# A change to a kernel

A Trainium2 kernel in raw Bass. Each change is traced through the code before it is run; then its result is given, and at the end why.

## The inputs

The reference program's inputs, by name, type and shape:

~~~text
L0_attn_x: float32 [16, 256, 128]
L0_attn_W_in: float32 [128, 512]
L0_attn_conv_w: float32 [4, 1, 256]
L0_attn_conv_b: float32 [256]
L0_attn_W_x: float32 [256, 96]
L0_attn_W_dt: float32 [64, 256]
L0_attn_b_dt: float32 [256]
L0_attn_A_log: float32 [256, 16]
L0_attn_D: float32 [256]
L0_attn_W_out: float32 [256, 128]
L0_ffn_gate_w: float32 [128, 64]
L0_ffn_gate_b: float32 [64]
L0_ffn_w1: float32 [64, 128, 512]
L0_ffn_b1: float32 [64, 512]
L0_ffn_w2: float32 [64, 512, 128]
L0_ffn_b2: float32 [64, 128]
~~~

## The kernel

This version passes the check below. Parts that the changes do not touch are left out, as marked.

~~~python
import concourse.bass as bass
from concourse import mybir
from contextlib import ExitStack
FP = mybir.dt.float32
BF = mybir.dt.bfloat16
HF = mybir.dt.float16
I32 = mybir.dt.int32
U32 = mybir.dt.uint32
ALU = mybir.AluOpType
ACT = mybir.ActivationFunctionType
P = 128
T = 4096
D = 128
NI = T // P
E = 64
CAP = 64
H = 512
HC = H // P
K = 3
PAIRS = E // 2
RING = 8
ROUNDS = PAIRS // RING
BS, SEQ = 16, 256
C2 = 2
NS = 16
DTR = 64
KC = 4
CH = 512
NQ = T // CH
EPS = 1e-5
SLOTS = 4
GS = NS // SLOTS
CW = P // SLOTS
NCG = C2 * P // CW
STEPS = 2 * NCG
RP = 7
PIECES = [(0, 4), (4, 8), (8, 16), (16, 24), (24, 32)]
OUT_PIECES = [(0, 8), (8, 16), (16, 24), (24, 28), (28, 32)]
PIECE = [next(q for q, (i0, i1) in enumerate(PIECES) if i0 <= 4 * g < i1) for g in range(8)]
class Sems:
    def __init__(self, ctx, nc, prefix):
        self._c, self._nc, self._p, self._d = ctx, nc, prefix, {}
    def again(self, use, totals):
        return Use(self, use, totals)
    def __call__(self, name):
        if name not in self._d:
            self._d[name] = self._c.enter_context(self._nc.semaphore(f"{self._p}_{name}"))
        return self._d[name]
class Use:
    def __init__(self, sems, use, totals):
        self._s, self._u, self._t = sems, use, totals
    def __call__(self, name):
        return self._s(name)
    def at(self, name, value):
        return self._s(name), self._u * self._t[name] + value
STAT_TOTALS = dict(stats=NI, meanvar=NI, rstd=6, root=1)
NEWTON = 13
LN_TOTALS = dict(normed=24, normed_act=8, transposed=8, xT=8)
MOE_TOTALS = dict(logits=5, m8=NI, ix8=NI, ixf=1, mdiff=1, gexp=1, gs=3, V=K, marks=2, mask=2, before=1, running=1,
# ... lines 60 to 62 left out
def macaron(nc, x_in, W_in, conv_w, conv_b, W_x, W_dt, b_dt, A_log, D_w, W_out,
            gate_w, gate_b, w1, b1, w2, b2, out):
    ctx = ExitStack()
    with ctx:
        def sb(name, shape, dt=FP):
            return ctx.enter_context(nc.sbuf_tensor(name, shape, dt))
        xn_dram = [nc.dram_tensor(f"xn_dram{f}", [T, D], FP).ap() for f in range(2)]
        y_dram = [nc.dram_tensor(f"y_dram{f}", [K * T, D], FP).ap() for f in range(2)]
        c_dram = nc.dram_tensor("c_dram", [NQ, NS, CH], FP).ap()
        dt_dram = nc.dram_tensor("dt_dram", [NQ, C2, P, CH], FP).ap()
        b2_dram = nc.dram_tensor("b2_dram", [3, E, D], BF).ap()
        X = sb("X", [P, NI, D])
        R1 = sb("R1", [P, 4096])
        R2 = sb("R2", [P, 4096])
        BIG = sb("BIG", [P, 32768])
# ... lines 78 to 92 left out
        BT = sb("BT", [P, 4, NS])
# ... lines 94 to 103 left out
        earlier = sb("earlier", [P, P], BF)
# ... lines 105 to 123 left out
        XN = R1[:, :].rearrange("p (i d) -> p i d", d=D)
        XT = R2[:, :]
# ... lines 126 to 130 left out
        V = R2[:, 0:3072].bitcast(BF).rearrange("p (k e i) -> p k e i", k=K, i=NI)
# ... lines 132 to 135 left out
        W = BIG[:, B0 + 2048:B0 + 5120].bitcast(HF).rearrange("p (k e i) -> p k e i", k=K, i=NI)
# ... lines 137 to 155 left out
        YK = BIG[:, 0:K * 4096].rearrange("p (k i d) -> p k i d", k=K, d=D)
# ... lines 157 to 160 left out
        HH = [BIG[:, 24576 + 1024 * u:25600 + 1024 * u].rearrange("p (h t) -> p h t", h=C2) for u in range(3)]
        SG = [BIG[:, 27648 + 1024 * u:28672 + 1024 * u].rearrange("p (h t) -> p h t", h=C2) for u in range(2)]
# ... lines 163 to 168 left out
        DT, DTU = [state_more[:, u, :].rearrange("p (h t) -> p h t", h=C2) for u in range(2)]
        dT = [small[:, 1024 * u:1024 * u + 1024].rearrange("p (k c) -> p k c", k=4) for u in range(2)]
        ps = ctx.enter_context(nc.psum_tensor("ps", [P, 8, 512], FP))
        L = ps[:, 0:5, :].rearrange("p g (k e) -> p (g k) e", e=E)[:, 4:4 + NI]
        G = Sems(ctx, nc, "g")
        M = Sems(ctx, nc, "m")
        moe_sems, ln_sems = Sems(ctx, nc, "e"), Sems(ctx, nc, "l")
        MST = M.again(0, STAT_TOTALS)
        F = [moe_sems.again(n, MOE_TOTALS) for n in range(2)]
        LNS = [ln_sems.again(n, LN_TOTALS) for n in range(2)]
        LST = [ln_sems.again(n, STAT_TOTALS) for n in range(2)]
# ... lines 180 to 182 left out
        def inverse_root(e, S, i0, i1, n):
            def step(instruction):
                nonlocal n
                n += 1
                instruction.then_inc(S("rstd"), 1)
                e.wait_ge(*S.at("rstd", n))
            v, y, z, r = rs[:, 0, i0:i1], rs[:, 1, i0:i1], rs[:, 2, i0:i1], rstd[:, i0:i1]
            step(nc.vector.tensor_scalar(v, mv[:, i0:i1, 1], EPS, None, ALU.add))
            step(nc.vector.tensor_single_scalar(z.bitcast(I32), v.bitcast(I32), 1, ALU.arith_shift_right))
            step(nc.vector.tensor_scalar(r.bitcast(I32), z.bitcast(I32), -1.0, float(0x5F3759DF), ALU.mult, ALU.add))
            for k in range(3):
                step(nc.vector.tensor_tensor(y, r, r, ALU.mult))
                step(nc.vector.scalar_tensor_tensor(out=z, in0=y, scalar=-0.5, in1=v, op0=ALU.mult, op1=ALU.mult))
                step(nc.vector.scalar_tensor_tensor(out=r, in0=z, scalar=1.5, in1=r, op0=ALU.add, op1=ALU.mult))
            step(nc.vector.scalar_tensor_tensor(out=nmr[:, i0:i1], in0=mv[:, i0:i1, 0], scalar=-1.0, in1=r,
                                                op0=ALU.mult, op1=ALU.mult))
        def root_vector(e, S, i0, i1, n, m):
            def step(instruction):
                nonlocal n
                n += 1
                instruction.then_inc(S("rstd"), 1)
                e.wait_ge(*S.at("rstd", n))
# ... lines 205 to 207 left out
            step(nc.vector.reciprocal(r, z))
            step(nc.vector.tensor_tensor(y, r, r, ALU.mult))
            step(nc.vector.scalar_tensor_tensor(out=z, in0=y, scalar=-0.5, in1=v, op0=ALU.mult, op1=ALU.mult))
            step(nc.vector.scalar_tensor_tensor(out=r, in0=z, scalar=1.5, in1=r, op0=ALU.add, op1=ALU.mult))
            step(nc.vector.scalar_tensor_tensor(out=nmr[:, i0:i1], in0=mv[:, i0:i1, 0], scalar=-1.0, in1=r,
                                                op0=ALU.mult, op1=ALU.mult))
        def root_scalar(e, S, i0, i1, n):
            e.wait_ge(*S.at("rstd", n + 1))
            nc.scalar.activation(rs[:, 2, i0:i1], rs[:, 0, i0:i1], ACT.Sqrt).then_inc(S("root"), 1)
        def ln_stats(e, S, g0, g1, before_stats=None):
            for g in range(g0, g1 + 1):
                for i in range(4 * g, 4 * g + 4) if g < g1 else ():
                    if before_stats:
                        before_stats(i)
                    nc.vector.bn_stats(st[:, i, :], X[:, i, :]).then_inc(S("stats"), 1)
                for i in range(4 * g - 4, 4 * g) if g > g0 else ():
                    e.wait_ge(*S.at("stats", i + 1))
                    nc.vector.bn_aggr(mv[:, i, :], st[:, i, :]).then_inc(S("meanvar"), 1)
        def ln_vector(e, S, g0, before_stats=None):
            ln_stats(e, S, g0, 8, before_stats)
            e.wait_ge(*S.at("meanvar", NI))
            root_vector(e, S, 0, NI, 0, 0)
        def ln_normalise(e, S):
            for i in range(NI):
                if i % 4 < 3:
                    nc.vector.tensor_scalar(XN[:, i, :], X[:, i, :], mv[:, i, 0:1], rstd[:, i:i + 1],
                                            ALU.subtract, ALU.mult).then_inc(S("normed"), 1)
        def ln_scalar(e, S, ST):
            root_scalar(e, ST, 0, NI, 0)
            e.wait_ge(*ST.at("rstd", STAT_TOTALS["rstd"]))
            for i in range(3, NI, 4):
                nc.scalar.activation(XN[:, i, :], X[:, i, :], ACT.Identity, bias=nmr[:, i:i + 1],
                                     scale=rstd[:, i:i + 1]).then_inc(S("normed_act"), 1)
        def ln_transpose(e, S, g):
            e.wait_ge(*S.at("normed", 3 * g + 3))
            e.wait_ge(*S.at("normed_act", g + 1))
            if g >= 3:
                e.wait_ge(*S.at("xT", g - 2))
            for k in range(4):
                last = nc.tensor.transpose(ps[:, 5 + g % 3, k * P:(k + 1) * P], XN[:, 4 * g + k, :], ident[:, :])
            last.then_inc(S("transposed"), 1)
        def ln_copy(e, S, g):
            e.wait_ge(*S.at("transposed", g + 1))
            src = ps[:, 5 + g % 3, :].rearrange("d (k p) -> d k p", k=4)
            dst = XT.rearrange("d (i p) -> d i p", i=NI)[:, 4 * g:4 * g + 4, :]
            nc.scalar.activation(dst, src, ACT.Copy).then_inc(S("xT"), 1)
        EARLY = (2, 3)
        def weights(name, f, r, s):
            if type(r) is int and r == ROUNDS - 1 and s in EARLY:
                b = RING + EARLY.index(s)
                return b, G(f"{name}_{b}"), 16 * (f + 1)
            loads = ROUNDS - (s in EARLY)
            return s, G(f"{name}_{s}"), 16 * (loads * f + r + 1) + (16 * (ROUNDS * f + r + 1) if name == "w2" else 0)
        def moe_sync(e, S, f):
            def load_w1(r, s):
                b, loaded, _ = weights("w1", f, r, s)
                e.dma_start(w1s[b], w1v[bass.ds(RING * r + s, 1)].rearrange("o d a h -> (o d) a h"))\
                    .then_inc(loaded, 16)
            def load_w2(r, s):
                b, loaded, _ = weights("w2", f, r, s)
                e.dma_start(wbuf[b][:, 1024:2048].rearrange("p (a h) -> p a h", a=2),
                            w2v[bass.ds(RING * r + s, 1)].rearrange("o p a h -> (o p) a h")).then_inc(loaded, 16)
            def load_b2(r, s):
                e.dma_start(b2s[s], b2v[bass.ds(RING * r + s, 1)].rearrange("o w a d -> (o w) a d")).then_inc(G(f"w2_{s}"), 16)
            def reload_w1(j, s, r):
                if not (type(r) is int and r == ROUNDS - 1 and s in EARLY):
                    e.wait_ge(*S.at("h_psum", j - RING + 1))
                    load_w1(r, s)
            def reload_w2(j, s, r):
                e.wait_ge(*S.at("y_psum", j - RING + 1))
                load_b2(r, s)
                if not (type(r) is int and r == ROUNDS - 1 and s in EARLY):
                    load_w2(r, s)
# ... lines 281 to 294 left out
            for k in range(K):
                e.dma_start(y_dram[f][k * T:(k + 1) * T, :].rearrange("(p i) d -> p i d", p=P),
                            zeros[:, :].unsqueeze(1).broadcast_to([P, 32, 128])).then_inc(S("zeroed"), 16)
            for s in range(2):
                reload_w1(RING + s, s, 1)
# ... lines 300 to 307 left out
        def moe_scalar(e, S, LS, f, between=None):
# ... lines 309 to 315 left out
            def xt_copy(j, s, r):
                e.wait_ge(*S.at("x_psum", j + 1))
                if not (type(j) is int and j < 2):
                    e.wait_ge(*S.at("h_psum", j - 1))
                nc.scalar.activation(xt[s % 2], ps[:, 7 * (s % 2), 0:P], ACT.Copy).then_inc(S("xt"), 1)
            def gelu(j, s, r):
                e.wait_ge(*S.at("hb", j + 1))
                if not (type(j) is int and j < 2):
                    e.wait_ge(*S.at("y_psum", j - 1))
                nc.scalar.activation(hT[s % 2].rearrange("p c n -> p (c n)"), hb[s % 2], ACT.Gelu)\
                    .then_inc(S("hT"), 1)
            def gate_diagonals(j, s, r):
                if f == 1 and s % 4 == 3:
                    return
                for k in range(K):
                    nc.scalar.activation(gdiag[k][:, bass.ds(P * j, P)], ident[:, :], ACT.Copy,
                                         scale=gate[:, bass.ds(j, 1), k]).then_inc(S("gdiag"), 1)
# ... lines 333 to 338 left out
        def pipeline(e, ring, rounds, stages, start=0):
            def one(r):
                for s in range(ring):
                    for lead, do in stages:
                        j, slot, rr = ring * r + s + lead, (s + lead) % ring, r + (s + lead) // ring
                        if type(r) is int and not 0 <= j < ring * rounds:
                            continue
                        do(j, slot, rr)
            one(start)
            with e.Fori(start + 1, rounds - 1) as r:
                one(r)
            one(rounds - 1)
        def moe_tensor(e, S, LS, f, between=None):
            def tiles(g):
                return range(max(0, 8 * g - 4), min(NI, 8 * g + 4))
            def logits(g):
                e.wait_ge(*LS.at("xT", min(8, 2 * g + 1)))
                for i in tiles(g):
                    last = nc.tensor.matmul(L[:, i, :], XT[:, i * P:i * P + P], gw[:, :],
                                            start=False, stop=(i == tiles(g)[-1]))
                last.then_inc(S("logits"), 1)
            def keep_clock(bank, count):
                for _ in range(count):
                    nc.tensor.matmul(ps[:, bank, :], ones[:, :], ones[:, :].unsqueeze(1).broadcast_to([P, 4, P]),
                                     start=True, stop=True)
            if f == 0:
                e.wait_ge(G("ones"), 3)
                keep_clock(5, 10)
                e.wait_ge(G("gwb"), 32)
            else:
                e.wait_ge(M("scanned"), STEPS * NQ)
                e.wait_ge(M("y"), 2 * NQ)
            for g in range(5):
                n = len(tiles(g))
                nc.tensor.matmul(L[:, tiles(g)[0]:tiles(g)[0] + n, :], one[:, :],
                                 gb[:, :].unsqueeze(1).broadcast_to([1, n, E]), start=True, stop=False)
            keep_clock(5, 6 if f == 0 else 12)
            if f == 1:
                e.wait_ge(M("x"), NQ)
# ... lines 378 to 419 left out
            def later(j):
                return not (type(j) is int and j < 2)
            def t_in(j, s, r):
                e.wait_ge(G(f"gathered{s}"), 16 * (ROUNDS * f + r + 1))
                if later(j):
                    e.wait_ge(*S.at("xt", j - 1))
                nc.tensor.transpose(ps[:, 7 * (s % 2), 0:P], xg[s], ident[:, :]).then_inc(S("x_psum"), 1)
            def mm1(j, s, r):
                e.wait_ge(*S.at("xt", j + 1))
                b, loaded, count = weights("w1", f, r, s)
                e.wait_ge(loaded, count)
                if later(j):
                    e.wait_ge(*S.at("hs", j - 1))
                for a in range(2):
                    last = nc.tensor.matmul(ps[a * CAP:(a + 1) * CAP, 1 + s % 2, :], xt[s % 2][:, a * CAP:(a + 1) * CAP],
                                            w1s[b][:, a, :], start=True, stop=True)
                last.then_inc(S("h_psum"), 1)
            def ht(j, s, r):
                e.wait_ge(*S.at("hs", j + 1))
                if later(j):
                    e.wait_ge(*S.at("hb", j - 1))
                for c in range(HC):
                    last = nc.tensor.transpose(ps[:, 3 + s % 2, c * P:(c + 1) * P],
                                               hs[s % 2].rearrange("n (p c) -> n c p", c=HC)[:, c, :], ident[:, :])
                last.then_inc(S("ht_psum"), 1)
# ... lines 445 to 471 left out
        def gate_sums(e, S, f, g, part=None):
            tiles = 4 if f == 0 else 3
            if g == 0:
                e.wait_ge(*S.at("gdiag", K * (NI if f == 0 else NI // 4 * 3)))
                e.wait_ge(*S.at("yo", PAIRS))
            e.wait_ge(G(f"yk{PIECE[g]}"), 16 * K * (f + 1))
            if g >= 4:
                e.wait_ge(*S.at("x", g - 3))
            for i in (0, 1, 2, 3)[2 * part if part else 0:tiles if part != 0 else 2]:
                for k in range(K):
                    last = nc.tensor.matmul(ps[:, g % 4, i * P:(i + 1) * P],
# ... lines 483 to 486 left out
        def moe_vector(e, S, LS, f, before_stats=None):
            ln_vector(e, LST[f], 0 if f == 0 else 3, before_stats)
            ln_normalise(e, LS)
            for g in range(6):
                for i in range(max(0, 8 * g - 12), min(NI, 8 * g - 4)):
                    e.wait_ge(*S.at("m8", i + 1))
                    nc.vector.max_index(ix8[:, i, :], m8[:, i, :], L[:, i, :]).then_inc(S("ix8"), 1)
                for i in range(max(0, 8 * g - 4), min(NI, 8 * g + 4)):
                    e.wait_ge(*S.at("logits", g + 1))
                    nc.vector.max(m8[:, i, :], L[:, i, :]).then_inc(S("m8"), 1)
            e.wait_ge(*S.at("ix8", NI))
            nc.vector.tensor_copy(ixb[:, :, :].rearrange("p k (j q) -> p j q k", j=4),
                                  ix8[:, :, 0:K].rearrange("p (q j) k -> p j q k", j=4)).then_inc(S("ixf"), 1)
            nc.vector.tensor_tensor(gate[:, :, :], m8[:, :, 0:K], m8[:, :, 0:1].broadcast_to([P, NI, K]),
                                    ALU.subtract).then_inc(S("mdiff"), 1)
            e.wait_ge(*S.at("ixf", 1))
            e.wait_ge(G("code"), 3 + f)
            for k in range(K):
                nc.vector.tensor_tensor(V[:, k], iotaE, ixb[:, k, :].unsqueeze(1).broadcast_to([P, E, NI]),
                                        ALU.is_equal).then_inc(S("V"), 1)
            for k in range(1, K):
                e.wait_ge(*S.at("V", k + 1))
                if k > 1:
                    e.wait_ge(*S.at("marks", k - 1))
                nc.vector.tensor_tensor(marks, V[:, 0] if k == 1 else marks, V[:, k], ALU.add)\
                    .then_inc(S("marks"), 1)
            for k in range(K):
                nc.vector.tensor_tensor(W[:, k], V[:, k], number[:, :].unsqueeze(1).broadcast_to([P, E, NI]),
                                        ALU.mult).then_inc(S("W"), 1)
            e.wait_ge(*S.at("before", 1))
            e.wait_ge(*S.at("mask", 2))
            nc.vector.tensor_tensor_scan(running.rearrange("p e q -> p (e q)"), mask.rearrange("p e q -> p (e q)"),
                                         ps[:, 7, :], 0.0, ALU.mult, ALU.add).then_inc(S("running"), 1)
            e.wait_ge(*S.at("running", 1))
            prefix_j = prefix.rearrange("p e (j q) -> p j e q", j=4)
# ... lines 522 to 528 left out
            e.wait_ge(*S.at("prefix", 4))
            nc.vector.tensor_tensor(picked, V, prefix.unsqueeze(1).broadcast_to([P, K, E, NI]), ALU.mult)\
                .then_inc(S("picked"), 1)
            half = E // 2
# ... lines 533 to 538 left out
            for k in range(K):
                nc.vector.tensor_tensor(place[k], iotaE, picked[:, k, 0:1, :].broadcast_to([P, CAP, NI]),
                                        ALU.is_equal).then_inc(S("place"), 1)
            e.wait_ge(*S.at("gexp", 1))
# ... lines 543 to 546 left out
            nc.vector.scalar_tensor_tensor(out=gate[:, :, :], in0=gate[:, :, :], scalar=0.5,
                                           in1=gsum[:, :].unsqueeze(2).broadcast_to([P, NI, K]),
                                           op0=ALU.mult, op1=ALU.mult).then_inc(S("gs"), 1)
            sums = ps[:, 6, 0:K * E].rearrange("p (k e) -> p k e", k=K)
            e.wait_ge(*S.at("halves", 1))
            e.wait_ge(G("later_by"), 2 * K)
            nc.vector.scalar_tensor_tensor(out=codes, in0=sums, scalar=0.0, in1=later_by[:, :, :],
                                           op0=ALU.is_gt, op1=ALU.mult).then_inc(S("gathered_codes"), 1)
            e.wait_ge(*S.at("gathered_codes", 1))
            nc.vector.tensor_tensor(codes, sums, codes, ALU.add).then_inc(S("gathered_codes"), 1)
# ... lines 557 to 569 left out
            nc.vector.tensor_tensor(tok_idx[:, :], part[:, 0, :], part[:, 1, :], ALU.add).then_inc(S("decode"), 1)
            nc.vector.tensor_scalar(empty, whole, 0.0, float(2 * K * T), ALU.is_equal, ALU.mult).then_inc(S("decode"), 1)
            nc.vector.tensor_scalar(ci[:, :], ci[:, :], 12, 12, ALU.arith_shift_right, ALU.logical_shift_left)\
                .then_inc(S("decode"), 1)
# ... lines 574 to 577 left out
            def later(j):
                return not (type(j) is int and j < 2)
            def h_copy(j, s, r):
                e.wait_ge(*S.at("h_psum", j + 1))
                if later(j):
                    e.wait_ge(*S.at("ht_psum", j - 1))
                nc.vector.tensor_copy(hs[s % 2], ps[:, 1 + s % 2, :]).then_inc(S("hs"), 1)
            def bias1(j, s, r):
                e.wait_ge(*S.at("ht_psum", j + 1))
                if later(j):
                    e.wait_ge(*S.at("hT", j - 1))
                bias = b1T[:, bass.ds(2 * HC * j, 2 * HC)].unsqueeze(2).broadcast_to([P, 2 * HC, CAP])
                nc.vector.tensor_tensor(hb[s % 2].rearrange("p (c n) -> p c n", n=CAP),
                                        ps[:, 3 + s % 2, :].rearrange("p (c n) -> p c n", n=CAP), bias,
                                        ALU.add).then_inc(S("hb"), 1)
            def y_copy(j, s, r):
                e.wait_ge(*S.at("y_psum", j + 1))
                if f or not (type(r) is int and r == 0):
                    e.wait_ge(G(f"scattered{s}"), 16 * (ROUNDS * f + r))
                nc.vector.tensor_copy(yo[s], ps[:, 5 + s % 2, 0:D]).then_inc(S("yo"), 1)
# ... lines 598 to 601 left out
        def moe_sum(e, S, g):
            e.wait_ge(*S.at("sum", g + 1))
            t = X[:, 4 * g:4 * g + 4, :].rearrange("p i d -> p (i d)")
            nc.vector.tensor_tensor(t, t, ps[:, g % 4, :], ALU.add).then_inc(S("x"), 1)
        def moe_residual(e, S, f, g):
            i = 4 * g + 3
            e.wait_ge(G(f"yk{PIECE[g]}"), 16 * K * (f + 1))
            for k in range(K):
                if k:
                    e.wait_ge(*S.at("x4", K * g + k))
                nc.vector.scalar_tensor_tensor(out=X[:, i, :], in0=YK[:, k, i, :], scalar=gate[:, i, k:k + 1],
                                               in1=X[:, i, :], op0=ALU.mult, op1=ALU.add).then_inc(S("x4"), 1)
                if k == 0:
                    e.wait_ge(*S.at("sum", g + 1))
                    t = X[:, 4 * g:4 * g + 3, :].rearrange("p i d -> p (i d)")
                    nc.vector.tensor_tensor(t, t, ps[:, g % 4, 0:3 * D], ALU.add).then_inc(S("x"), 1)
# ... lines 618 to 627 left out
            def gather(j):
                s = j % RING
                if j >= RING:
                    e.wait_ge(*S.at("x_psum", j - RING + 1))
                nc.gpsimd.indirect_dma_start(
                    xg[s], None, xn_dram[f], bass.IndirectOffsetOnAxis(tok_idx[:, j:j + 1].bitcast(U32), 0),
                    bounds_check=T - 1, oob_is_err=False).then_inc(G(f"gathered{s}"), 16)
# ... lines 635 to 646 left out
        def wait(e, name, value):
            if value > 0:
                e.wait_ge(M(name), value)
        def place_of(n):
            return n // 8, n // 4 % 2, n % 4
        def mamba_sync(e):
            def load_rows(b, h):
                wait(e, f"dt_stored{h}", 16 * (b + 1))
                wait(e, "dA", STEPS * (b - 1) + 8 * h + 8)
                for slot in range(SLOTS):
                    e.dma_start(dtR[h][CW * slot:CW * slot + CW], dt_dram[b, h].rearrange("(j c) t -> c j t", j=SLOTS))\
                        .then_inc(M(f"dt_rows{h}"), 16)
            for b in range(-1, NQ):
                if b >= 0:
# ... lines 661 to 665 left out
                    for slot in range(SLOTS):
                        e.dma_start(Cf[b % 2][CW * slot:CW * slot + CW].rearrange("p g b t -> p (g b t)"),
                                    c_dram[b].rearrange("(s g) t -> s (g t)", s=SLOTS)[slot].unsqueeze(0)
                                    .broadcast_to([CW, GS * CH])).then_inc(M("c_loaded"), 16)
                    load_rows(b, 1)
                f = b + 1
                if f < NQ:
                    wait(e, "bc", f + 1)
                    for bb in range(2):
                        e.dma_start(c_dram[f].rearrange("n (b k s) -> n b k s", k=4, b=2)[:, bb],
                                    bc[NS:2 * NS, :].rearrange("n (k b s) -> n b k s", k=4, b=2)[:, bb])\
                            .then_inc(M("c_stored"), 16)
                    for h in range(C2):
                        wait(e, "dt", 2 * f + h + 1)
                        e.dma_start(dt_dram[f, h], DT[:, h, :]).then_inc(M(f"dt_stored{h}"), 16)
        def t_bank(f):
            return 7 if f == 1 else 6
        def raw_bank(f, h):
            return 5 - h if f == 1 else 6 - h
        def x_bank(b):
            return 4 + b if b < 2 else 7
        def mamba_tensor(e):
            def transposes(f):
                wait(e, "xn", f + 1)
                if f != 1:
                    wait(e, "gate", 2 * f - 2)
                for j in range(4):
                    last = nc.tensor.transpose(ps[:, t_bank(f), j * P:j * P + P], XNc[:, j, :], ident[:, :])
                last.then_inc(M("t_psum"), 1)
            def raw(f, h):
                if h == 0:
                    wait(e, "XT", f + 1)
                else:
                    wait(e, "y", 2 * f - 4)
                    if f == 1:
                        wait(e, "BT", 1)
                nc.tensor.matmul(ps[:, raw_bank(f, h), :], Wr[:, h * P:h * P + P], XTp[f % 2][:, :, KC - 1:KC - 1 + SEQ],
                                 start=True, stop=True).then_inc(M("raw_psum"), 1)
            def gates(b, h):
                wait(e, "dt", min(2 * NQ, 2 * b + 3 + h))
                nc.tensor.matmul(ps[:, 6 + h, :], Wg[:, h * P:h * P + P], XTp[b % 2][:, :, KC - 1:KC - 1 + SEQ],
                                 start=True, stop=True).then_inc(M("gate_psum"), 1)
            def x_proj(b):
                wait(e, "x", b - 2)
                if b != 1:
                    wait(e, "dtuT", 2 * b)
                wait(e, "h", b + 1)
                for h in range(C2):
                    last = nc.tensor.matmul(ps[0:DTR + 2 * NS, x_bank(b), :], Wx[:, h, :], HH[b % 3][:, h, :],
                                            start=(h == 0), stop=(h == C2 - 1))
                last.then_inc(M("x_psum"), 1)
            def block_of(row, k):
                return row.rearrange("p (k m) -> p k m", k=4)[:, k]
            def b_transposes(b):
                wait(e, "bc", b + 1)
                wait(e, "y", 2 * b - 3)
                wait(e, "BT", b)
                if b == 1:
                    wait(e, "tap", 12)
                for k in range(4):
                    last = nc.tensor.transpose(ps[:, 4, NS * k:NS * k + NS], block_of(bc[0:NS, :], k),
                                               ident[DTR:DTR + NS, DTR:DTR + NS])
                last.then_inc(M("bt_psum"), 1)
            def dt_proj(b, h):
                wait(e, "bc", b + 1)
                if b == 0 and h == 1:
                    wait(e, "XT", 2)
                if b == 1:
                    wait(e, "dt", h + 1)
                    wait(e, "dtuT", 2)
                nc.tensor.matmul(ps[:, 6 + h, :], Wdt[:, h * P:h * P + P], ts, start=True, stop=True)\
                    .then_inc(M("dt_psum"), 1)
            def dtu_transposes(b, m):
                wait(e, "dtu", 2 * b + 2)
                if m == 0:
                    wait(e, "gate", 2 * b)
                else:
                    wait(e, "dtuT", 2 * b + 1)
                for k in range(2):
                    for h in range(C2):
                        last = nc.tensor.transpose(ps[:, 7, C2 * P * k + P * h:C2 * P * k + P * h + P],
                                                   block_of(DTU[:, h, :], 2 * m + k), ident[:, :])
                last.then_inc(M("dtuT_psum"), 1)
            def dbu(st):
                q, n = divmod(st, STEPS)
                h, gp, j = place_of(n)
                c0 = P * h + CW * j
                wait(e, "scanned", st - 1)
                if st == 0:
                    e.wait_ge(*F[0].at("x", 8))
                if n == 0:
                    wait(e, "diag", 2 * q + 2)
                    wait(e, "diag_pool", q + 2)
                    wait(e, "diag_act", q)
                    wait(e, "dtuT", 2 * q + 2)
                for k in range(4):
                    for b in range(2):
                        for slot in range(SLOTS):
                            n0 = GS * slot + 2 * gp
                            last = nc.tensor.matmul(
                                ps[CW * slot:CW * slot + CW, 2 * (st % 2) + b, :]
                                .rearrange("p (g k s) -> p k g s", g=2, k=4)[:, k],
                                dT[q % 2][64 * b:64 * b + 64, k, c0:c0 + CW],
                                dB[q % 2][64 * b:64 * b + 64, k, n0:n0 + 2, :], start=True, stop=True)
                last.then_inc(M("dbu"), 1)
            def skip(q, h):
                if h == 0:
                    wait(e, "BT", min(NQ, q + 2))
                    wait(e, "y", 2 * q - 1)
                else:
                    wait(e, "tap", min(6 * NQ, 6 * q + 18))
                    wait(e, "y", 2 * q)
                wait(e, "h", q + 1)
                nc.tensor.matmul(ps[:, 4 + h, :], diagD[:, h, :], HH[q % 3][:, h, :], start=True, stop=False)\
                    .then_inc(M("skip"), 1)
            def sum_states(q, h, gp, g):
                st = STEPS * q + 8 * h + 4 * gp
                wait(e, "prod", st + 4)
                for j in range(SLOTS):
                    last = nc.tensor.matmul(ps[CW * j:CW * j + CW, 4 + h, :], fold32[:, :], prod[(st + j) % RP][:, :, g, :],
                                            start=False, stop=(gp == 1 and g == 1))
                if g == 1:
                    last.then_inc(M("summed"), 1)
            def residual(q):
                wait(e, "dtuT", min(2 * NQ, 2 * q + 6))
                wait(e, "x", q)
                if q == NQ - 1:
                    for _ in range(14):
                        nc.tensor.matmul(ps[:, 7, :], ones[:, :], ones[:, :].unsqueeze(1).broadcast_to([P, 4, P]),
                                         start=True, stop=True)
                nc.tensor.matmul(ps[:, 7, :], ident[:, :], X[:, 4 * q:4 * q + 4, :].rearrange("p j d -> p (j d)"),
                                 start=True, stop=False)
            def out_proj(q, j0, j1):
                if j0 == 0:
                    if q < NQ - 1:
                        residual(q)
                    wait(e, "y", 2 * q + 2)
                for j in range(j0, j1):
                    for h in range(C2):
                        last = nc.tensor.matmul(ps[:, 7, P * j:P * j + P],
                                                SG[q % 2][:, h, P * j:P * j + P],
                                                Wout[:, h, :], start=False, stop=(j == 3 and h == C2 - 1))
                if j1 == 4:
                    last.then_inc(M("o_psum"), 1)
            for _ in range(14):
                nc.tensor.matmul(ps[:, 7, :], ones[:, :], ones[:, :].unsqueeze(1).broadcast_to([P, 4, P]),
                                 start=True, stop=True)
            for g in range(3):
                gate_sums(e, F[0], 0, g)
            e.wait_ge(M("pads"), 3)
            e.wait_ge(G("mw"), 16 * 6)
            e.wait_ge(M("diagD"), C2)
            transposes(0)
            gate_sums(e, F[0], 0, 3, 0)
# ... lines 820 to 902 left out
        def mamba_scalar(e):
            def normalise(q):
                wait(e, "t_psum", q)
                if q < 3:
                    wait(e, "rstd", (6, 12, 12 + NEWTON)[q])
                for j in range(4):
                    i = 4 * q + j
                    last = nc.scalar.activation(XNc[:, j, :], X[:, i, :], ACT.Identity, bias=nmr[:, i:i + 1],
                                                scale=rstd[:, i:i + 1])
                last.then_inc(M("xn"), 1)
            def xt_copy(f):
                wait(e, "t_psum", f + 1)
                wait(e, "gate_psum", 2 * f - 2)
                nc.scalar.activation(XTp[f % 2][:, :, KC - 1:].rearrange("d b (p j) -> d b p j", j=4),
                                     ps[:, t_bank(f), :].rearrange("d (j b p) -> d b p j", j=4, b=2), ACT.Copy)\
                    .then_inc(M("XT"), 1)
            def raw_copy(f, h):
                wait(e, "raw_psum", 2 * f + h + 1)
                wait(e, "skip", 2 * f - 4)
                nc.scalar.activation(HH[f % 3][:, h, :], ps[:, raw_bank(f, h), :], ACT.Identity, bias=vcol[:, h, 0:1],
                                     scale=vcol[:, h, 1 + KC:2 + KC]).then_inc(M("raw"), 1)
            def gate_copy(b, h):
                wait(e, "gate_psum", 2 * b + h + 1)
                wait(e, "o_psum", b - 1)
                nc.scalar.activation(SG[b % 2][:, h, :].rearrange("p (j t) -> p j t", j=4),
                                     ps[:, 6 + h, :].rearrange("p (t j) -> p j t", j=4), ACT.Copy).then_inc(M("gate"), 1)
            def silu_of(f):
                wait(e, "tap", 6 * f + 6)
                nc.scalar.activation(HH[f % 3], HH[f % 3], ACT.Silu).then_inc(M("h"), 1)
            def silus(q, f, run, front):
                if front:
                    silu_of(f)
                if run:
                    wait(e, "gate", 2 * q + 2)
                    nc.scalar.activation(SG[q % 2], SG[q % 2], ACT.Silu).then_inc(M("sg"), 1)
                nc.scalar.preload_act_table_set("natural_log_exp_and_others")
            def x_parts(b):
                wait(e, "x_psum", b + 1)
                wait(e, "dt_psum", 2 * b)
                nc.scalar.activation(ts[0:DTR, :], ps[0:DTR, x_bank(b), :], ACT.Copy)
                wait(e, "bt_psum", b)
                wait(e, "c_stored", 32 * b)
                nc.scalar.activation(bc.rearrange("n (k b s) -> n b k s", k=4, b=2),
                                     ps[DTR:DTR + 2 * NS, x_bank(b), :].rearrange("n (b k s) -> n b k s", k=4, b=2),
                                     ACT.Copy).then_inc(M("bc"), 1)
            def softplus_rest(b, h):
                m = 2 * b + h + 1
                wait(e, "dt_psum", m)
                wait(e, "dtuT_psum", 2 * b)
                z = DTU[:, h, :]
                nc.scalar.activation(z, ps[:, 6 + h, :], ACT.Abs).then_inc(M("soft"), 1)
                wait(e, "soft", 3 * m - 2)
                nc.scalar.activation(z, z, ACT.Exp, scale=-1.0).then_inc(M("soft"), 1)
                wait(e, "soft", 3 * m - 1)
                nc.scalar.activation(z, z, ACT.Ln, bias=1.0).then_inc(M("soft"), 1)
            def bt_copy(b):
                wait(e, "bt_psum", b + 1)
                wait(e, "diag", 2 * b)
                wait(e, "diag_pool", b and b + 1)
                wait(e, "diag_act", b - 1)
                nc.scalar.activation(BT[:, :, :], ps[:, 4, 0:4 * NS].rearrange("p (k n) -> p k n", k=4), ACT.Copy)\
                    .then_inc(M("BT"), 1)
            def dtu_copy(b, m):
                wait(e, "dtuT_psum", 2 * b + m + 1)
                nc.scalar.activation(dT[b % 2][:, 2 * m:2 * m + 2], ps[:, 7, :].rearrange("p (k c) -> p k c", k=2),
                                     ACT.Copy).then_inc(M("dtuT"), 1)
            def x_copy(q):
                wait(e, "o_psum", q + 1)
                nc.scalar.activation(X[:, 4 * q:4 * q + 4, :].rearrange("p j d -> p (j d)"), ps[:, 7, :], ACT.Copy)\
                    .then_inc(M("x"), 1)
            def diagonal(b, n0, n1):
                wait(e, "BT", b + 1)
                wait(e, "dbu", STEPS * (b - 1))
                for n in range(n0, n1):
                    last = nc.scalar.activation(dB[b % 2][:, 3, n, :], fold64[:, :], ACT.Copy, scale=BT[:, 3, n:n + 1])
                if n1 == NS:
                    last.then_inc(M("diag_act"), 1)
            def decays(st):
# ... lines 981 to 1037 left out
                    if n == 2 and back:
                        dtu_copy(b, 0)
                    if n == 3 and front:
                        xt_copy(f)
                    if n == 4 and back:
                        dtu_copy(b, 1)
                    if n == 5 and front:
                        raw_copy(f, 0)
                    if n == 6 and front:
                        raw_copy(f, 1)
                    if n == 8 and q + 3 < NQ:
                        normalise(q + 3)
                    if n == 9 and q >= 1:
                        x_copy(q - 1)
                    if n == 9 and (run or front):
                        silus(q, f, run, front)
                    if n == 11 and front:
                        x_parts(f)
                    if n == 12 and front:
                        softplus_rest(f, 0)
                    if n == 13 and front:
                        softplus_rest(f, 1)
                    if n == 14 and front:
                        bt_copy(f)
                    if n == 15 and back:
                        gate_copy(b, 0)
                        gate_copy(b, 1)
            nc.scalar.preload_act_table_set("sqrt_and_others")
            x_copy(NQ - 1)
        def mamba_vector(e):
            def stats(i0, i1):
                for i in range(i0, i1):
                    if i % 4 == 0:
                        e.wait_ge(*F[0].at("x", i // 4 + 1))
                    nc.vector.bn_stats(st[:, i, :], X[:, i, :]).then_inc(M("stats"), 1)
                for i in range(i0, i1):
                    wait(e, "stats", i + 1)
                    nc.vector.bn_aggr(mv[:, i, :], st[:, i, :]).then_inc(M("meanvar"), 1)
            def statistics(i0, i1, n):
                wait(e, "meanvar", i1)
                inverse_root(e, MST, i0, i1, n)
            for u in range(2):
                nc.vector.memset(XTp[u][:, :, 0:KC - 1], 0.0).then_inc(M("pads"), 1)
            nc.vector.memset(ts[DTR:DTR + 1, :], 1.0).then_inc(M("pads"), 1)
            def diagonal(b, k):
                wait(e, "BT", b + 1)
                wait(e, "dbu", STEPS * (b - 1))
                nc.vector.tensor_tensor(dB[b % 2][:, k], fold64[:, :].unsqueeze(1).broadcast_to([P, NS, 64]),
                                        BT[:, k, :].unsqueeze(2).broadcast_to([P, NS, 64]), ALU.mult)\
                    .then_inc(M("diag"), 1)
            def tap(f, h, k):
                back = KC - 1 - k
                if k:
                    wait(e, "tap", 6 * f + 3 * h + k)
                else:
                    wait(e, "raw", 2 * f + h + 1)
                o = HH[f % 3][:, h, :].rearrange("p (b t) -> p b t", b=2)[:, :, back:]
                row = ps[:, raw_bank(f, h), :].rearrange("p (b t) -> p b t", b=2)[:, :, 0:SEQ - back]
                nc.vector.scalar_tensor_tensor(out=o, in0=row, scalar=vcol[:, h, 2 + k:3 + k], in1=o,
                                               op0=ALU.mult, op1=ALU.add).then_inc(M("tap"), 1)
            def dt(b, h):
                wait(e, "soft", 3 * (2 * b + h + 1))
                wait(e, f"dt_stored{h}", 16 * b)
                nc.vector.scalar_tensor_tensor(out=DT[:, h, :], in0=ps[:, 6 + h, :], scalar=0.0, in1=DTU[:, h, :],
                                               op0=ALU.max, op1=ALU.add).then_inc(M("dt"), 1)
            def y_out(q, h):
                wait(e, "summed", 4 * q + 2 * h + 2)
                wait(e, "sg", q + 1)
                g = SG[q % 2][:, h, :].rearrange("p (j t) -> p j t", j=4)
                nc.vector.tensor_tensor(g, ps[:, 4 + h, :].rearrange("p (t j) -> p j t", j=4), g, ALU.mult)\
                    .then_inc(M("y"), 1)
            def scan(st):
                wait(e, "dA", st + 1)
                wait(e, "dbu", st + 1)
                wait(e, "prod", st - 2)
                u = 2 * (st % 2)
                nc.vector.tensor_tensor_scan(state[st % 3], dA[:, st % 6].rearrange("p b g t -> p (b g t)"),
                                             ps[:, u:u + 2, :].rearrange("p b n -> p (b n)"), 0.0, ALU.mult, ALU.add)\
                    .then_inc(M("scanned"), 1)
            def last_times_c():
                st = STEPS * NQ - 1
                wait(e, "scanned", st + 1)
                wait(e, "c_loaded", 16 * SLOTS * NQ)
                wait(e, "summed", (st - RP) // 4 + 1)
                gp = place_of(STEPS - 1)[1]
                nc.vector.tensor_tensor(prod[st % RP], state[st % 3].rearrange("p (b g t) -> p b g t", b=2, g=2),
                                        Cf[(NQ - 1) % 2][:, 2 * gp:2 * gp + 2].rearrange("p g b t -> p b g t"),
                                        ALU.mult).then_inc(M("prod"), 1)
            moe_sum(e, F[0], 0)
            stats(0, 4)
            wait(e, "meanvar", 4)
            root_vector(e, MST, 0, 4, 0, 0)
            moe_sum(e, F[0], 1)
            stats(4, 8)
# ... lines 1132 to 1152 left out
            for q in range(NQ + 1):
                b, f = q + 1, q + 2
                run, prev, back, front = 0 <= q < NQ, q >= 1, 0 <= b < NQ, f < NQ
                for n in range(STEPS):
# ... lines 1157 to 1160 left out
                    if q >= 1 and n == 0 and back:
                        dt(b, 1)
                    if n - (3 if q == 0 else 0) in (0, 1) and back:
                        diagonal(b, n - (3 if q == 0 else 0))
                    if q == NQ and n == 0:
                        last_times_c()
# ... lines 1167 to 1176 left out
        def mamba_residual_ahead(e, i):
            if i % 4 == 0:
                e.wait_ge(M("x"), i // 4 + 1)
        def mamba_pool(e):
            def times_c(st):
                q, n = divmod(st, STEPS)
                gp = place_of(n)[1]
                wait(e, "scanned", st + 1)
                if n == 0:
                    wait(e, "c_loaded", 16 * SLOTS * (q + 1))
                if st >= RP:
                    wait(e, "summed", (st - RP) // 4 + 1)
                nc.gpsimd.tensor_tensor(prod[st % RP], state[st % 3].rearrange("p (b g t) -> p b g t", b=2, g=2),
                                        Cf[q % 2][:, 2 * gp:2 * gp + 2].rearrange("p g b t -> p b g t"), ALU.mult)\
                    .then_inc(M("prod"), 1)
            def dtu(b, h):
                wait(e, "dt", 2 * b + h + 1)
                wait(e, "h", b + 1)
                nc.gpsimd.tensor_tensor(DTU[:, h, :].rearrange("p (k b s) -> p b k s", k=4, b=2),
                                        DT[:, h, :].rearrange("p (b k s) -> p b k s", k=4, b=2),
                                        HH[b % 3][:, h, :].rearrange("p (b k s) -> p b k s", k=4, b=2), ALU.mult)\
                    .then_inc(M("dtu"), 1)
            def diagonal(b, k):
                wait(e, "BT", b + 1)
                wait(e, "dbu", STEPS * (b - 1))
                nc.gpsimd.tensor_tensor(dB[b % 2][:, k], fold64[:, :].unsqueeze(1).broadcast_to([P, NS, 64]),
                                        BT[:, k, :].unsqueeze(2).broadcast_to([P, NS, 64]), ALU.mult)\
                    .then_inc(M("diag_pool"), 1)
            for q in range(-2, NQ):
# ... lines 1206 to 1283 left out
            def expert_numbers():
                nc.gpsimd.iota(iotaE, pattern=[[1, E], [0, NI]], base=0, channel_multiplier=0,
                               allow_small_or_imprecise_dtypes=True).then_inc(G("code"), 1)
# ... lines 1287 to 1325 left out
        def _(e):
            nc.scalar.preload_act_table_set("sqrt_and_others")
            moe_scalar(e, F[0], LNS[0], 0, constants_scalar)
            e.wait_ge(G("A"), 2)
            mamba_scalar(e)
            moe_scalar(e, F[1], LNS[1], 1)
        @block.vector
        def _(e):
            for k in range(K):
                for t in range(2):
                    nc.vector.memset(later_by[t * CAP:(t + 1) * CAP, k, :], float(T * k + T // 2 * t))\
                        .then_inc(G("later_by"), 1)
            moe_vector(e, F[0], LNS[0], 0, lambda i: e.wait_ge(G(f"x{i // 8}"), 32) if i % 8 == 0 else None)
            mamba_vector(e)
            moe_vector(e, F[1], LNS[1], 1, lambda i: mamba_residual_ahead(e, i))
            for g in range(8):
                moe_residual(e, F[1], 1, g)
        @block.tensor
        def _(e):
            e.wait_ge(G("ident"), 1)
            moe_tensor(e, F[0], LNS[0], 0, constants_tensor)
            mamba_tensor(e)
            moe_tensor(e, F[1], LNS[1], 1)
_INS = ['L0_attn_x', 'L0_attn_W_in', 'L0_attn_conv_w', 'L0_attn_conv_b', 'L0_attn_W_x', 'L0_attn_W_dt',
        'L0_attn_b_dt', 'L0_attn_A_log', 'L0_attn_D', 'L0_attn_W_out', 'L0_ffn_gate_w', 'L0_ffn_gate_b',
        'L0_ffn_w1', 'L0_ffn_b1', 'L0_ffn_w2', 'L0_ffn_b2']
_OUTS = [((BS, SEQ, D), 'float32')]
def kernel(**inputs):
# ... lines 1354 to 1358 left out
    for name in _INS:
        a = _np.ascontiguousarray(inputs[name])
        arrays[f"in_{name}"] = a
        args.append(nc.dram_tensor(f"in_{name}", a.shape, mybir.dt.from_np(a.dtype), kind="ExternalInput").ap())
    for i, (shape, dtype) in enumerate(_OUTS):
        dt = mybir.dt.from_np(_np.dtype(dtype))
        args.append(nc.dram_tensor(f"out_{i}", shape, dt, kind="ExternalOutput").ap())
# ... lines 1366 to 1369 left out
~~~

## The check

Each version is built for the chip and then run in the instruction-level simulator with its race detector on. The run must end, and the outputs must be finite and agree with the reference within bounds. A version can fail by a data race, a semaphore race, a deadlock, NaN or inf, wrong values, a read of memory that it has not written, or a refusal by the build. The simulator fills memory that was never written with NaN and refuses most reads of bytes that still belong to an earlier tile.

## Change 1, to the kernel above

~~~diff
--- before.py
+++ after.py
@@ -771,6 +771,8 @@
             def skip(q, h):
                 if h == 0:
                     wait(e, "BT", min(NQ, q + 2))
+                    if q >= 1:
+                        wait(e, "diag", 2 * min(NQ, q + 2))
                     wait(e, "y", 2 * q - 1)
                 else:
                     wait(e, "tap", min(6 * NQ, 6 * q + 18))
@@ -1080,10 +1082,15 @@
                 nc.vector.memset(XTp[u][:, :, 0:KC - 1], 0.0).then_inc(M("pads"), 1)
             nc.vector.memset(ts[DTR:DTR + 1, :], 1.0).then_inc(M("pads"), 1)
             def diagonal(b, k):
-                wait(e, "BT", b + 1)
+                if b < 2:
+                    wait(e, "BT", b + 1)
+                    column = BT[:, k, :]
+                else:
+                    wait(e, "bt_psum", b + 1)
+                    column = ps[:, 4, NS * k:NS * k + NS]
                 wait(e, "dbu", STEPS * (b - 1))
                 nc.vector.tensor_tensor(dB[b % 2][:, k], fold64[:, :].unsqueeze(1).broadcast_to([P, NS, 64]),
-                                        BT[:, k, :].unsqueeze(2).broadcast_to([P, NS, 64]), ALU.mult)\
+                                        column.unsqueeze(2).broadcast_to([P, NS, 64]), ALU.mult)\
                     .then_inc(M("diag"), 1)
             def tap(f, h, k):
                 back = KC - 1 - k
~~~

### Trace

1. Hunks.
- Hunk 1: `skip(q, 0)` on the tensor queue gains `wait(e, "diag", 2 * min(NQ, q + 2))` for q >= 1. Semaphore `diag`; the guarded write is PSUM bank 4.
- Hunk 2: VectorE `diagonal(b, k)` keeps `BT` for b < 2. For b >= 2 it waits on `bt_psum` and reads `ps[:, 4, NS*k:NS*k+NS]`. The multiply takes `column`.

2. Is the operand legal, and are its bytes written? `b_transposes(b)` writes `ps[:, 4, NS * k:NS * k + NS]`, [128, 16] for k = 0..3, columns 0..63. `bt_copy` copies those 64 columns unchanged into `BT[:, k, n]`, so column block k holds the same values. The other input, `fold64`, is in SBUF, so one input is in PSUM; the Trainium skill's PSUM page allows VectorE at most one tensor input there. The fp32 read is aligned. `bt_psum` rises once per b, so the value b+1 means the four transposes of b are complete. Read after write is closed.

3. Does the count in `skip` name the right read? `diag` rises twice per b, so 2(b+1) covers b. For q = 1: 2*3 = 6, covering b = 0, 1, 2. For q = 4: 12, covering b = 5. For q = 6: 16, b = 7, the last. For q = 7: 2*min(8, 9) = 16, the total, so it is reachable. For q = 0, b = 1 still reads `BT`, and no wait is needed. Only VectorE increments `diag`, in order. The write `start=True` of `skip` into bank 4 follows the reads.

4. Can another writer hit bank 4 between the transposes and the diagonals? `x_bank(b)` is 7 for b >= 2; `raw_bank(f, h)` is 6 or 5 for f >= 2; `dbu` uses banks 0..3; gates and dt use 6 and 7. `sum_states` at h = 0 follows `skip`. `b_transposes(b+1)` waits `y` 2b-1, which is `y_out(b-1, 0)`, after `skip(b-1, 0)`, after the diagonals of b. For b = 2 that is y 3 after skip(1, 0). The later MoE bias matmul into L waits `scanned` 128 and `y` 16. No overwrite remains.

5. Do ScalarE and VectorE now read bank 4 together? `bt_copy(b)` also starts at `bt_psum` b+1, and the diagonal no longer waits for `BT`. The Trainium skill's PSUM page counts read against read in one bank and quadrant as a collision. The two need an order from elsewhere. For b = 2, VectorE runs the diagonals at q = 1, n = 0 and 1; ScalarE runs `bt_copy(2)` at q = 0, n = 14. VectorE has passed scan(15), which waits `dA` 16. If decays are issued in the matching trip, dA 16 is issued at n = 15, after `bt_copy(2)`; the skill gives ScalarE as strict FIFO. The same holds for b = 5 at q = 4 (dA 64) and b = 7 at q = 6 (dA 96). `dt(b, 1)` gives only `soft`, from n = 13, too early to order it alone. The placement of `decays` is in a left-out part, so a lookahead of several steps would open this; the printed lines show none. The question stays a residual risk rather than a finding.

6. Can the new wait hang? The diagonals of b = q+1 wait `dbu` 16q, i.e. the previous pass. They sit at VectorE n = 0 and 1, among scans 16q and 16q+1 at latest. So `skip(q, 0)` must not be issued before dbu(16q+1) in the tensor queue. For q = 1: `skip(1, 0)` needs diag 6, whose second increment may follow scan(17), needing dbu 18. `skip` serves `sum_states`, which first waits `prod` 16q+4 = 20, so a place beside it is after these dbu's. The loop body of the tensor queue is left out; nothing printed places skip earlier. The new diagonals do not depend on `skip(q, 0)`: `b_transposes(q+1)` needs y 2q-1, the previous pass. No cycle is seen.

7. Do the other consumers of BT still hold? `bt_copy(b)` still waits `diag` 2b, `diag_pool` and `diag_act`, and GpSimd and ScalarE still read BT behind `BT` b+1. The buffer `dB[b % 2]` keeps its `dbu` wait.

8. Weighing: no fault is certain. The riskiest new access is the VectorE read of bank 4 beside `bt_copy`; the `dA` wait in `scan`, with ScalarE FIFO order, is the line that appears to close it. The overwrite is closed by the new `diag` wait. The expectation is a pass, with bank conflict and queue placement as residual risks.

Verdict before the run: it passes the check (chance of passing: 70 in 100).

### Result

The version failed with a data race.

~~~text
PsumBankConflict: PSUM bank conflict (core 0): DVE READ(ps) and the earlier Activation READ(ps) both use PSUM bank 4, partitions 0-31, and nothing orders them: the earlier instruction is Activation instruction #307 and engine DVE is only synchronized with Activation instructions through #304.
Prior Instruction I-2455 : ACT Activation wait:S[m_diag_act]>=1 out=[dt.float32@BT_set:[[64, 128], [1, 64]]] in=[dt.float32@ps_set+2048:[[4096, 128], [1, 64]], 0, 1, 0] func=ActivationFunctionType.Copy  update:S[m_BT]++1
Current Instruction I-4665 : DVE TensorTensor wait:S[m_dbu]>=16 out=[dt.float32@BIG_set+16384:[[32768, 128], [1, 1024]]] in=[dt.float32@fold64_set:[[64, 128], [0, 16], [1, 64]], dt.float32@ps_set+2048:[[4096, 128], [1, 16], [0, 64]]] op=AluOpType.mult  update:S[m_diag]++1
~~~

## Why change 1 failed

Another version passed the same check. Against the failing version:

~~~diff
--- before.py
+++ after.py
@@ -1082,12 +1082,9 @@
                 nc.vector.memset(XTp[u][:, :, 0:KC - 1], 0.0).then_inc(M("pads"), 1)
             nc.vector.memset(ts[DTR:DTR + 1, :], 1.0).then_inc(M("pads"), 1)
             def diagonal(b, k):
-                if b < 2:
-                    wait(e, "BT", b + 1)
-                    column = BT[:, k, :]
-                else:
-                    wait(e, "bt_psum", b + 1)
-                    column = ps[:, 4, NS * k:NS * k + NS]
+                wait(e, "bt_psum", b + 1)
+                wait(e, "BT", b + 1)
+                column = BT[:, k, :] if b < 2 else ps[:, 4, NS * k:NS * k + NS]
                 wait(e, "dbu", STEPS * (b - 1))
                 nc.vector.tensor_tensor(dB[b % 2][:, k], fold64[:, :].unsqueeze(1).broadcast_to([P, NS, 64]),
                                         column.unsqueeze(2).broadcast_to([P, NS, 64]), ALU.mult)\
~~~

`diagonal(2, k)` dropped `wait(e, "BT", b + 1)` and waits on `bt_psum` 3 instead, while its input moved to `ps[:, 4, NS * k:NS * k + NS]`. `bt_copy(2)` on ScalarE starts from the same `bt_psum` 3 and reads `ps[:, 4, 0:4 * NS]`.

The message fits b = 2. `m_diag_act>=1` is `wait(e, "diag_act", b - 1)` in `bt_copy`, and `m_dbu>=16` is `STEPS * (b - 1)` in `diagonal`. I-2455 is Activation #307, while VectorE is synchronized with ScalarE only through #304. The two reads of bank 4, partitions 0-31, are therefore unordered. Which activation #304 is cannot be read from the message.

The repair restores `wait(e, "BT", b + 1)` for every b. `bt_copy` raises `BT` on completion, so at `BT` 3 its read of bank 4 is over. `bt_copy(3)` waits `diag` 6, after both diagonals of b = 2. This is a cure, not a silencing. The `bt_psum` wait beside it is already implied, since `bt_copy` waits for it. In the passing kernel the same `BT` wait stood there, and the read was of SBUF.

A chip would be harmed if the reads overlap: the Trainium skill's PSUM page measures ScalarE-read with VectorE-read on one bank and quadrant as `PSUM_COLLISION`, with mostly wrong data for colliding readers. Not run on a chip.

The trace in hindsight. Step 5 went wrong. It named the exact pair, `bt_copy(2)` and the diagonal, and the rule, then let it go with "If decays are issued in the matching trip, dA 16 is issued at n = 15, after `bt_copy(2)`". That placement was assumed. Its remark that the printed lines show no lookahead passes over a printed hint of one: `dA[:, st % 6]` is a ring of six slots, which leaves room for decays issued ahead of the scan that uses them. A `dA` count then need not come from an activation behind `bt_copy(2)`, and the message's #304 against #307 shows that no wait of VectorE reached that far.

The printed evidence was enough to keep the question open: the diff removes the only wait in `diagonal` raised by `bt_copy`, and the same step had already found `soft` too early. Step 8 then called `dA` the closing line without a proof. The counts in steps 3 and 4 hold on recount: `diag` 6 covers b = 0 to 2, and 16 is the total.

When a VectorE read moves from an SBUF copy to the PSUM bank that ScalarE copies from, require an order between the two reads, such as a wait that ScalarE's copy itself raises or that provably follows it; two readers released by one TensorE semaphore still conflict on a bank and quadrant if nothing else orders them.
